# A change to a kernel

A Trainium2 kernel in raw Bass. Each change is traced through the code before it is run; then its result is given, and at the end why.

## The inputs

From the reference program:

~~~python
kernel_name = 'mk_flamingo_gated_d2_seqx_r8_2b9ef7'
~~~

The reference program's inputs, by name, type and shape:

~~~text
x: float32 [2, 512, 128]
ctx_1024: float32 [2, 77, 128]
mask_BxS2_bk0: bool [2, 77]
g_xattn: float32 [2]
g_ffn: float32 [2]
L0_xattn_Wq: float32 [128, 128]
L0_xattn_Wk: float32 [64, 128]
L0_xattn_Wv: float32 [128, 128]
L0_xattn_Wo: float32 [128, 128]
L0_xattn_lambda_q1: float32 [64]
L0_xattn_lambda_k1: float32 [64]
L0_xattn_lambda_q2: float32 [64]
L0_xattn_lambda_k2: float32 [64]
L0_ffn_Wr: float32 [128, 8]
L0_ffn_br: float32 [8]
L0_ffn_W1: float32 [8, 128, 512]
L0_ffn_b1: float32 [8, 512]
L0_ffn_W2: float32 [8, 512, 128]
L0_ffn_b2: float32 [8, 128]
L1_xattn_Wq: float32 [128, 1024]
L1_xattn_Wkv: float32 [128, 2048]
L1_xattn_Wo: float32 [1024, 128]
L1_xattn_bo: float32 [128]
L1_ffn_clip_x: float32 [1]
L1_ffn_clip_down: float32 [1]
L1_ffn_w_gate: float32 [352, 128]
L1_ffn_w_up: float32 [352, 128]
L1_ffn_w_down: float32 [128, 352]
~~~

## The kernel

This version passes the check below. Parts that the changes do not touch are left out, as marked.

~~~python
import math
from contextlib import ExitStack
import concourse.bass as bass
from concourse import mybir
F32 = mybir.dt.float32
F32R = mybir.dt.float32r
BF16 = mybir.dt.bfloat16
U8 = mybir.dt.uint8
ALU = mybir.AluOpType
ACT = mybir.ActivationFunctionType
AX = mybir.AxisListType.X
P = 128
B, N, D = 2, 512, 128
S = 77
T = B * N
NTILE = T // P
HD = D // 2
E, F = 8, 512
FT = F // P
H1, DH = 16, 64
INNER = H1 * DH
NI = INNER // P
HS = H1 * S
NB = -(-HS // P)
I = 352
IT = 3
ILAST = I - 2 * P
LAMBDA_INIT = 0.8 - 0.6 * math.exp(-0.3 * 12)
EPS = 1e-5
TOP_P = 0.8
QMAX = 127.0
MAGIC = 1.5 * 2.0 ** 23
NEG = -3.4028234663852886e38
CH_T0 = [0, 2, 5]
CH_NT = [2, 3, 3]
CAUSAL = S - N + 1
assert (N // P - 1) * P - 1 + CAUSAL <= 0, "rows before the last tile see no context token"
HG = [(0, 6), (6, 6), (12, 4)]
G3 = [(0, 3), (3, 3), (6, 2)]
EARLY = dict(ctxT=B * S, wkT2=2 * HD, wvT=D, woT=D, wq=D)
LATE = dict(b1T=E * FT, b2T=E, wr=E, gsc=6, br=E, bo=D, lam=4 * HD)
def ranges(widths):
    at, found = 0, {}
    for name, w in widths.items():
        found[name] = (at, at + w)
        at += w
    return found, at
def build(nc, x, early, late, mask, l1w_in, ffnw_in, experts, out):
    st = ExitStack()
    with st:
        def sb(name, shape, dt=F32):
            return st.enter_context(nc.sbuf_tensor(name, shape, dt))
        def sem(name):
            return st.enter_context(nc.semaphore(name))
        ps = st.enter_context(nc.psum_tensor("ps", [P, 8, 512], F32))
        gates_dram = nc.dram_tensor("gates_dram", (E, T), F32).ap()
        b1_dram = nc.dram_tensor("b1_dram", (E * FT, P), F32).ap()
        ident = sb("ident", [P, P])
        tie = sb("tie", [P, E, E])
        mhalf = sb("mhalf", [P, NTILE])
# ... lines 61 to 64 left out
        def of(t, at, name):
            return t[:, at[name][0]:at[name][1]]
# ... lines 67 to 86 left out
        VV = sb("VV", [S, B, 2, D])
# ... lines 88 to 105 left out
        G = sb("G", [P, 2, T])
# ... lines 107 to 126 left out
        VOT = sb("VOT", [P, B, H1 * S])
        VO = sb("VO", [P, B, NB, D])
# ... lines 129 to 131 left out
        SC = sb("SC", [P, B, H1, S])
        PR = sb("PR", [P, B, H1 * S])
        PT = sb("PT", [P, NB, P])
# ... lines 135 to 138 left out
        PTB = [PT, SC[:].rearrange("p b h s -> p (b h s)")[:, 0:NB * P].rearrange("p (j d) -> p j d", d=P)]
# ... lines 140 to 185 left out
        LAG = 2
        def nth(e, ft, ci):
            return 2 * (FT * e + ft) + ci + 1
        def h_slot(ft, ci):
            return (ft % 2) * 2 + ci
        def y_bank(slot, ci):
            return 4 + slot * 2 + ci
        def earlier(e, ft, back):
            m = ft - back
            return e + m // FT, m % FT, FT * e + m >= 0
        def tok(c):
            return CH_T0[c] * P, CH_NT[c] * P
        PVB = [(3, 0), (4, 1), (5, 2)]
        X2B = [3, 4, 5]
        SCB = [[2, 3, 4], [5, 6, 7]]
        VOU = [(b, j0, nj) for b in range(B) for j0, nj in ((0, 4), (4, 4), (8, 2))]
        VOB = [0, 1]
        GUB = 2
        XMB, HMB = 6, 0
        HQ_DVE, HQ_POOL = 0, 4
        PREP = ([("kT", a, n, 0) for a, n in G3] + [("A", a, n, par) for par in range(2) for a, n in G3]
                + [("vT", a, n, 0) for a, n in G3])
        VWORK = [("VOT", a, n, par) for par in range(2) for a, n in G3]
        def prep_copies(unit, bank, copy):
            kind, n0, cnt, par = unit
            if kind in ("kT", "vT"):
                dst = (kT1 if kind == "kT" else vT1)[:, n0:n0 + cnt, :]
                return copy(dst.rearrange("p i d -> p (i d)"), ps[:, bank, 0:cnt * B * S], 1.0)
            src = ps[:, bank, 0:cnt * B * S].rearrange("p (i b s) -> p i b s", b=B, s=S)
            dst = A1[:] if kind == "A" else VOT[:].rearrange("p b (h s) -> p b h s", s=S)
            dst = dst.rearrange("p b (i two) s -> p i two b s", two=2)[:, n0:n0 + cnt, par, :, :]
            return copy(dst, src, DH ** -0.5 if kind == "A" else 1.0)
        def vo_copies(v, copy):
            b, j0, nj = VOU[v]
            full = min(nj, HS // P - j0)
            last = copy(VO[:, b, j0:j0 + full, :].rearrange("p j d -> p (j d)"), ps[:, VOB[v % 2], 0:full * P], 1.0)
            if full < nj:
                w = HS % P
                last = copy(VO[0:w, b, j0 + full, :], ps[0:w, VOB[v % 2], full * P:(full + 1) * P], 1.0)
            return last
        def pt_copies_a(b, copy):
            dst, w = PTB[b], HS % P
            copy(dst[:, 0:4, :].rearrange("p j d -> p (j d)"), ps[:, 2, :], 1.0)
            if b == 0:
                copy(dst[:, 4:8, :].rearrange("p j d -> p (j d)"), ps[:, 3, :], 1.0)
            copy(dst[:, 8, :], ps[:, 4, 0:P], 1.0)
            return copy(dst[0:w, 9, :], ps[0:w, 4, P:2 * P], 1.0)
        def pt_copy_d(copy):
            return copy(PTB[1][:, 4:8, :].rearrange("p j d -> p (j d)"), ps[:, 3, :], 1.0)
# ... lines 235 to 244 left out
            def load_expert(e):
                if e >= 2:
                    eng.wait_ge(s["w2_split"], e - 1)
                    eng.wait_ge(s["w1_split"], e - 1)
                loaded = s[f"raw_loaded{e % 2}"]
                eng.dma_start(w1r[:, e % 2, :], experts[e, 0:1, 0:F].broadcast_to([P, F])).then_inc(loaded, 16)
                eng.dma_start(raw[:, e % 2, :], experts[e, :, :]).then_inc(loaded, 16)
            def load_gates(e):
                if e >= 2:
                    eng.wait_ge(s["y_mul"], 2 * (e - 1))
                eng.dma_start(G[:, e % 2, :], gates_dram[e:e + 1, :].broadcast_to([P, T])).then_inc(
                    s[f"g_loaded{e % 2}"], 16)
# ... lines 257 to 288 left out
        def _(eng):
            steps = [0]
            def step(ins):
                steps[0] += 1
                ins.then_inc(s["pool_step"], 1)
                eng.wait_ge(s["pool_step"], steps[0])
            def inv_root(c, n):
                t0, nt = CH_T0[c], CH_NT[c]
                eng.wait_ge(s["ve_ready"], n)
                eng.tensor_tensor(rstd[:, t0:t0 + nt], ve[:, t0:t0 + nt], mhalf[:, t0:t0 + nt], ALU.pow).then_inc(
                    s["rstd_ready"], 1)
            eng.memset(xm[:, :, 0:1], 1.0).then_inc(s["pool_const"], 1)
            step(eng.memset(mhalf[:], -0.5))
            step(eng.memset(ident[:], 0.0))
            eng.affine_select(out=ident[:], in_=ident[:], compare_op=ALU.not_equal, fill=1.0, base=0,
                              pattern=[[-1, P]], channel_multiplier=1).then_inc(s["pool_const"], 1)
            for c in range(3):
# ... lines 306 to 310 left out
            def fold(e):
                eng.wait_ge(s[f"raw_loaded{e % 2}"], 32 * (e // 2 + 1))
                w1 = raw[:, e % 2, 0:F]
                step(eng.tensor_tensor(w1, w1, w1r[:, e % 2, :], ALU.subtract))
                e0, _, row = [part for part in B1 if part[0] <= e][-1]
                eng.wait_ge(s["b1_loaded"], 48)
                eng.tensor_copy(raw[0:1, e % 2, 0:F], row[:, F * (e - e0):F * (e - e0 + 1)]).then_inc(s["w1_folded"], 1)
            def split_low(e):
                eng.wait_ge(s["whi_ready"], 2 * e + 1)
                if e >= 2:
                    eng.wait_ge(s["up_done"], nth(e - 2, FT - 1, 1))
                eng.tensor_tensor(w1lo[:, e % 2, :], raw[:, e % 2, 0:F], w1hi[:, e % 2, :].bitcast(F32),
                                  ALU.subtract).then_inc(s["w1_split"], 1)
                eng.wait_ge(s["whi_ready"], 2 * e + 2)
                if e >= 2:
                    eng.wait_ge(s["down_done"], nth(e - 2, FT - 1, 1))
                eng.tensor_tensor(w2lo[:, e % 2, :], raw[:, e % 2, F:], w2hi[:, e % 2, :].bitcast(F32),
                                  ALU.subtract).then_inc(s["w2_split"], 1)
            def inv_rms(c):
                t0, nt = CH_T0[c], CH_NT[c]
                eng.wait_ge(s["sq_ready"], c + 1)
                step(eng.tensor_scalar(ms[:, t0:t0 + nt], ss[:, t0:t0 + nt], 1.0 / D, EPS, ALU.mult, ALU.add))
                eng.tensor_tensor(rms[:, t0:t0 + nt], ms[:, t0:t0 + nt], mhalf[:, t0:t0 + nt], ALU.pow).then_inc(
                    s["rms_ready"], 1)
# ... lines 335 to 369 left out
            eng.wait_ge(s["shi_ready"], 1)
            half, it = divmod(HQ_POOL, IT)
            t = slice(half * 512, (half + 1) * 512)
            eng.tensor_scalar(hq[:, it, t], hq[:, it, t], shi[:], MAGIC, ALU.mult, ALU.add).then_inc(s["hqf_ready_p"], 1)
        @block.scalar
        def _(eng):
            eng.wait_ge(s["kv0_ready"], 1)
            eng.activation(kv0T[:].rearrange("p a b -> p (a b)"), ps[:, 7, 0:2 * B * S], ACT.Copy).then_inc(s["kv0_evac"], 1)
            eng.wait_ge(s["late_loaded"], 16)
            eng.activation(gth[:, 0:4], gsc[:, 0:4], ACT.Tanh)
            eng.activation(gth[:, 4:6], gsc[:, 4:6], ACT.Tanh, scale=0.5).then_inc(s["tanh_ready"], 1)
            eng.wait_ge(s["a0_ready"], 1)
            eng.activation(A0[:, :, 0, :], ps[:, 6, 0:B * S].rearrange("p (b s) -> p b s", b=B), ACT.Copy,
                           scale=HD ** -0.5).then_inc(s["a0_evac_a"], 1)
            def xt_evac(c):
                t0, w = tok(c)
                eng.wait_ge(s["xt_ready"], c + 1)
                eng.activation(xT[:, t0:t0 + w], ps[:, c, 0:w], ACT.Copy).then_inc(s["xt_evac"], 1)
            def exps(c):
                eng.wait_ge(s["nmx0_ready"], c + 1)
                for j in range(CH_NT[c]):
                    for h in range(2):
                        i = 2 * (CH_T0[c] + j) + h
                        last = eng.activation(E0[:, CH_T0[c] + j, h, :], ps[:, 3 + c, (2 * j + h) * S:(2 * j + h + 1) * S],
                                              ACT.Exp, bias=nmx0[:, i:i + 1], accum_out=se0[:, i:i + 1])
                last.then_inc(s["exp0_ready"], 1)
            def wt_evac(c):
                t0, nt = CH_T0[c], CH_NT[c]
                eng.wait_ge(s["wt_ready"], c + 1)
                eng.activation(wT[:, t0:t0 + nt, :].rearrange("p t d -> p (t d)"), ps[0:S, c, 0:nt * P],
                               ACT.Copy).then_inc(s["wt_evac"], 1)
            def squares(c):
                eng.wait_ge(s["pv_ready"], c + 1)
                for j in range(CH_NT[c]):
                    t = CH_T0[c] + j
                    last = eng.activation(sq[:, t, :], ps[:, PVB[c][0], j * D:(j + 1) * D], ACT.Square,
                                          accum_out=ss[:, t:t + 1])
                last.then_inc(s["sq_ready"], 1)
            def split_high(e):
                eng.wait_ge(s["w1_folded"], e + 1)
                if e >= 2:
                    eng.wait_ge(s["up_done"], nth(e - 2, FT - 1, 1))
                eng.activation(w1hi[:, e % 2, :], raw[:, e % 2, 0:F], ACT.Copy).then_inc(s["whi_ready"], 1)
                if e >= 2:
                    eng.wait_ge(s["down_done"], nth(e - 2, FT - 1, 1))
                eng.activation(w2hi[:, e % 2, :], raw[:, e % 2, F:], ACT.Copy).then_inc(s["whi_ready"], 1)
            def copy(dst, src, scale):
                return eng.activation(dst, src, ACT.Copy, scale=scale)
            def prep_evacs(lo, hi):
                for u in range(lo, hi):
                    if u % 2 == 0:
                        eng.wait_ge(s["prep_ready"], u + 1)
                        prep_copies(PREP[u], 6, copy).then_inc(s["pevac_a"], 1)
            for c in range(3):
                xt_evac(c)
            eng.activation(b1rows[:], ps[0:E * FT, 0, 2 * P:3 * P], ACT.Copy).then_inc(s["b1_evac"], 1)
            vvp = ps[0:S, 5, :].rearrange("p (b a d) -> p b a d", b=B, a=2)
            eng.activation(VV[:, :, 0, :], vvp[:, :, 0, :], ACT.Copy)
            eng.wait_ge(s["tgli_ready"], 1)
            eng.activation(VV[:, :, 1, :], vvp[:, :, 1, :], ACT.Copy, scale=tgli[0:S, :]).then_inc(s["vv_evac"], 1)
            eng.wait_ge(s["lam_summed"], 1)
            eng.activation(lam_e[:], lam_s[:], ACT.Exp).then_inc(s["lam_exp"], 1)
            exps(0)
            exps(1)
            prep_evacs(0, 3)
            wt_evac(0)
            exps(2)
            squares(0)
            wt_evac(1)
            prep_evacs(3, 5)
            squares(1)
            wt_evac(2)
            prep_evacs(5, 7)
            squares(2)
            prep_evacs(7, 9)
            split_high(0)
            split_high(1)
            for c in range(3):
                t0, w = tok(c)
                eng.wait_ge(s["x2t_ready"], c + 1)
                eng.activation(xhi[:, t0:t0 + w], ps[:, X2B[c], 0:w], ACT.Copy).then_inc(s["xhi_ready"], 1)
            for c in range(3):
                t0, w = tok(c)
                eng.wait_ge(s["xlo_ready"], c + 1)
                eng.activation(xT[:, t0:t0 + w], ps[:, X2B[c], 0:w], ACT.Copy).then_inc(s["xt2_evac"], 1)
            for e in range(E):
                for ft in range(FT):
                    for ci in range(2):
                        hs = h_slot(ft, ci)
                        eng.wait_ge(s["up_done"], nth(e, ft, ci))
                        e0, f0, there = earlier(e, ft, 2)
                        if there:
                            eng.wait_ge(s["down_done"], nth(e0, f0, ci))
                        eng.activation(hhi[:, hs, :], ps[:, hs, :], ACT.Relu).then_inc(s["hi_ready"], 1)
                    if (e, ft) == (0, 0):
                        prep_evacs(9, 12)
                    if (e, ft) == (0, 1):
                        eng.wait_ge(s["lgsub_ready"], 1)
                        eng.activation(pr[:], lg[:], ACT.Exp).then_inc(s["lgexp_ready"], 1)
                    if (e, ft) == (1, 1):
                        for i in range(2):
                            eng.wait_ge(s["gt_ready"], i + 1)
                            eng.activation(gateT[:, i * 512:(i + 1) * 512], ps[0:E, 6 + i, :], ACT.Copy).then_inc(
                                s["gt_evac"], 1)
                    if ft == 2 and 1 <= e < E - 1:
                        split_high(e + 1)
            for u, unit in enumerate(VWORK):
                eng.wait_ge(s["vw_ready"], u + 1)
                prep_copies(unit, u % 2, copy).then_inc(s["vw_evac"], 1)
            eng.wait_ge(s["wgu_ready"], 1)
            for n in range(2):
                last = eng.activation(wguT[:, n, :, :].rearrange("p t d -> p (t d)"), ps[:, 6 + n, 0:IT * P], ACT.Copy,
                                      bias=-MAGIC)
            last.then_inc(s["wgu_evac"], 1)
            eng.wait_ge(s["xt_ready"], 4)
            eng.activation(xT[:, 0:2 * P], ps[:, 5, 0:2 * P], ACT.Copy).then_inc(s["xt_evac"], 1)
            eng.wait_ge(s["vw_evac"], len(VWORK))
            for b in range(B):
                eng.activation(PR[:, b, :], VOT[:, b, :], ACT.Copy, scale=1.0 / S, accum_out=usum[:, b:b + 1]).then_inc(
                    s["usum_ready"], 1)
            def vo_evacs(lo, hi):
                for v in range(lo, hi):
                    eng.wait_ge(s["vo_ready"], v + 1)
                    vo_copies(v, copy).then_inc(s["vo_evac"], 1)
            eng.wait_ge(s["usum_ready"], B)
            for h in range(H1):
                if h == HG[-1][0]:
                    vo_evacs(0, 2)
                if h in [h0 for h0, nh in HG]:
                    eng.wait_ge(s["nmx1_ready"], [h0 for h0, nh in HG].index(h) + 1)
                last = eng.activation(PR[:, 0, h * S:(h + 1) * S], SC[:, 0, h, :], ACT.Exp, bias=nmx1[:, 0, h:h + 1],
                                      accum_out=se1[:, 0, h:h + 1])
            last.then_inc(s["exp1_ready"], 1)
            eng.wait_ge(s["u_ready"], 1)
            eng.activation(urow[:].rearrange("p b d -> p (b d)"), ps[:, 2, 0:B * P], ACT.Copy, scale=gth[:, 1:2]).then_inc(
                s["urow_evac"], 1)
            eng.wait_ge(s["nmx1_ready"], len(HG) + 1)
            eng.activation(PR[:, 1, :], SC[:, 1, :, :].rearrange("p h s -> p (h s)"), ACT.Exp).then_inc(s["exp1_ready"], 1)
            vo_evacs(2, 4)
            eng.wait_ge(s["pt_ready"], 1)
            pt_copies_a(0, copy).then_inc(s["pt_evac_a"], 1)
            vo_evacs(4, 6)
            eng.wait_ge(s["pt_ready"], 2)
            pt_copies_a(1, copy).then_inc(s["pt_evac_a"], 1)
            eng.wait_ge(s["wq_ready"], 1)
            eng.activation(wdT[:, 0:2, :].rearrange("p t d -> p (t d)"), ps[:, 5, 0:2 * P], ACT.Copy, bias=-MAGIC)
            eng.activation(wdT[0:ILAST, 2, :], ps[0:ILAST, 5, 2 * P:3 * P], ACT.Copy, bias=-MAGIC).then_inc(s["wq_evac"], 1)
            eng.wait_ge(s["sd_ready"], 1)
            eng.activation(sdg[:], ps[:, 5, 3 * P:4 * P], ACT.Copy, scale=gth[:, 3:4]).then_inc(s["sd_evac"], 1)
            eng.wait_ge(s["sxi_ready"], 1)
            eng.activation(xn[:, 4:8, :], xn[:, 4:8, :], ACT.Copy, scale=sxi[:], bias=MAGIC).then_inc(s["qf_a"], 1)
            for u in range(2 * IT):
                half, it = divmod(u, IT)
                rows = P if it < 2 else ILAST
                eng.wait_ge(s["gu_ready"], u + 1)
                if u >= 2:
                    eng.wait_ge(s["h_ready"], u - 1)
                eng.activation(sl[0:rows, u % 2, :], ps[0:rows, 2 * (u % 3) + GUB, :], ACT.Silu,
                               scale=gsx[0:rows, it:it + 1]).then_inc(s["sl_ready"], 1)
            eng.wait_ge(s["shi_ready"], 1)
            for u in range(2 * IT):
                if u not in (HQ_DVE, HQ_POOL):
                    half, it = divmod(u, IT)
                    rows = P if it < 2 else ILAST
                    hv = hq[0:rows, it, half * 512:(half + 1) * 512]
                    eng.activation(hv, hv, ACT.Copy, scale=shi[0:rows, :], bias=MAGIC).then_inc(s["hqf_ready"], 1)
            eng.wait_ge(s["out_ready"], 2)
            eng.dma_start(out.rearrange("b (t p) d -> p b t d", p=P)[:, 1, 0:3, :], xs[:, 5:8, :]).then_inc(
                s["out_stored"], 16)
        @block.tensor
        def _(eng):
            def tr(dst, src, n=P):
                return eng.transpose(dst, src, ident[0:n, 0:n])
            def mm(dst, lhsT, rhs, start=True, stop=True):
                return eng.matmul(dst, lhsT, rhs, start=start, stop=stop)
            eng.wait_ge(s["early_loaded"], 16)
            mm(ps[:, 7, 0:B * S], wkT2, ctxT)
            mm(ps[:, 7, B * S:2 * B * S], wvT, ctxT).then_inc(s["kv0_ready"], 1)
            for b in range(B):
                mm(ps[0:S, 5, b * 256:b * 256 + P], ctxT[:, b * S:(b + 1) * S], wvT)
            eng.wait_ge(s["kv0_evac"], 1)
            for h in range(2):
                mm(ps[:, 6 + h, 0:B * S], wq0_sb[h * HD:(h + 1) * HD, :], kv0T[h * HD:(h + 1) * HD, 0, :])
            for b in range(B):
                last = mm(ps[0:S, 5, b * 256 + P:b * 256 + 2 * P], kv0T[:, 1, b * S:(b + 1) * S], woT)
            last.then_inc(s["a0_ready"], 1)
            eng.wait_ge(s["pool_const"], 2)
            def transposes(c, bank, n, src):
                eng.wait_ge(s["xn_ready"], n)
                for j in range(CH_NT[c]):
                    last = tr(ps[:, bank, j * P:(j + 1) * P], src[:, CH_T0[c] + j, :])
                return last
            def batch(c, j):
                return j if c == 0 else c - 1
            def scores(c):
                eng.wait_ge(s["xt_evac"], c + 1)
                for j in range(CH_NT[c]):
                    t = CH_T0[c] + j
                    last = mm(ps[:, 3 + c, j * 2 * S:(j + 1) * 2 * S], xT[:, t * P:(t + 1) * P],
                              A0[:, batch(c, j), :, :].rearrange("p h s -> p (h s)"))
                last.then_inc(s["sc0_ready"], 1)
            def attend(c):
                eng.wait_ge(s["w_ready"], c + 1)
                for j in range(CH_NT[c]):
                    last = tr(ps[0:S, c, j * P:(j + 1) * P], Wt[:, CH_T0[c] + j, :])
                last.then_inc(s["wt_ready"], 1)
                prep(3 + c, 4 + c)
                eng.wait_ge(s["wt_evac"], c + 1)
                for a in range(2):
                    for j in range(CH_NT[c]):
                        last = mm(ps[:, PVB[c][a], j * P:(j + 1) * P], wT[:, CH_T0[c] + j, :], VV[:, batch(c, j), a, :])
                last.then_inc(s["pv_ready"], 1)
            def products(unit, bank):
                kind, n0, cnt, par = unit
                rows = slice(par * DH, (par + 1) * DH)
                for m in range(cnt):
                    i = n0 + m
                    dst = ps[:, bank, m * B * S:(m + 1) * B * S]
                    if kind in ("kT", "vT"):
                        o = (INNER if kind == "vT" else 0) + i * P
                        last = mm(dst, wkv1_sb[:, o:o + P], ctxT)
                    elif kind == "A":
                        last = mm(dst, wq1T[rows, i, :], kT1[rows, i, :])
                    else:
                        last = mm(dst, wo1_sb[rows, i, :], vT1[rows, i, :])
                return last
            def prep(lo, hi):
                for u in range(lo, hi):
                    if u == 0:
                        eng.wait_ge(s["l1wa_loaded"], 16)
                    if u == 3 * len(G3):
                        eng.wait_ge(s["l1wb_loaded"], 16)
                    if u == len(G3):
                        eng.wait_ge(s["pevac_a"], (u + 1) // 2)
                        eng.wait_ge(s["pevac_d"], u // 2)
                    elif u >= 2:
                        eng.wait_ge(s["pevac_a" if u % 2 == 0 else "pevac_d"], (u - 2) // 2 + 1)
                    products(PREP[u], 6 + u % 2).then_inc(s["prep_ready"], 1)
            def vwork(lo, hi):
                for u in range(lo, hi):
                    if u == 0:
                        eng.wait_ge(s["lo_ready"], nth(E - 1, 2, 1))
                    if u >= 2:
                        eng.wait_ge(s["vw_evac"], u - 1)
                    products(VWORK[u], u % 2).then_inc(s["vw_ready"], 1)
            eng.wait_ge(s["late_loaded"], 16)
            tr(ps[0:E * FT, 0, 2 * P:3 * P], b1T)
            for c in range(3):
                transposes(c, c, c + 1, xn).then_inc(s["xt_ready"], 1)
            eng.wait_ge(s["a0_evac_a"], 1)
            eng.wait_ge(s["a0_evac_d"], 1)
            scores(0)
            scores(1)
            eng.wait_ge(s["vv_evac"], 1)
            scores(2)
            prep(0, 3)
            for c in range(3):
                attend(c)
            prep(6, 7)
            eng.wait_ge(s["x1_ready"], 1)
            transposes(0, X2B[0], 4, xm).then_inc(s["x2t_ready"], 1)
            prep(7, 10)
            transposes(1, X2B[1], 5, xm).then_inc(s["x2t_ready"], 1)
            transposes(2, X2B[2], 6, xm).then_inc(s["x2t_ready"], 1)
            prep(10, 12)
            def up(e, ft):
                if ft == 0:
                    eng.wait_ge(s["w1_split"], e + 1)
                if e == 0 and ft < 2:
                    eng.wait_ge(s["x1_ready"], 3)
                    eng.wait_ge(s["xlo_ready"], 3)
                    if ft == 1:
                        eng.wait_ge(s["xt2_evac"], 3)
                e0, f0, there = earlier(e, ft, 2)
                wh, wl = w1hi[:, e % 2, ft * P:(ft + 1) * P], w1lo[:, e % 2, ft * P:(ft + 1) * P]
                for ci in range(2):
                    if there:
                        eng.wait_ge(s["lo_ready"], nth(e0, f0, ci))
                    t = slice(ci * 512, (ci + 1) * 512)
                    dst = ps[:, h_slot(ft, ci), :]
                    mm(dst, wh, xhi[:, t], True, False)
                    mm(dst, wh, xlo[:, t], False, False)
                    mm(dst, wl, xhi[:, t], False, True).then_inc(s["up_done"], 1)
            def down(e, ft):
                if ft == 0:
                    eng.wait_ge(s["w2_split"], e + 1)
                    if e >= 2:
                        eng.wait_ge(s["y_mul"], 2 * (e - 1))
                    if e == 1:
                        eng.wait_ge(s["gt_evac"], 2)
                wh, wl = w2hi[:, e % 2, ft * D:(ft + 1) * D], w2lo[:, e % 2, ft * D:(ft + 1) * D]
                for ci in range(2):
                    hs = h_slot(ft, ci)
                    dst = ps[:, y_bank(e % 2, ci), :]
                    eng.wait_ge(s["lo_ready"], nth(e, ft, ci))
                    mm(dst, wh, hhi[:, hs, :], ft == 0, False)
                    mm(dst, wh, hlo[:, hs, :], False, False)
                    mm(dst, wl, hhi[:, hs, :], False, ft == FT - 1).then_inc(s["down_done"], 1)
            for e in range(E):
                for ft in range(FT):
                    up(e, ft)
                    e0, f0, there = earlier(e, ft, LAG)
                    if there:
                        down(e0, f0)
                    if (e, ft) == (0, 1):
                        eng.wait_ge(s["pevac_d"], len(PREP) // 2)
                        eng.wait_ge(s["wr_ready"], 1)
                        for t in range(NTILE):
                            last = mm(ps[:, 7, t * E:(t + 1) * E], xT[:, t * P:(t + 1) * P], wr_sb[:])
                        last.then_inc(s["logit_ready"], 1)
                    if (e, ft) == (1, 1):
                        eng.wait_ge(s["gate_ready"], 1)
                        for t in range(NTILE):
                            last = tr(ps[0:E, 6 + t // 4, (t % 4) * P:(t % 4 + 1) * P], gate[:, t, :])
                            if t % 4 == 3:
                                last.then_inc(s["gt_ready"], 1)
            down(E - 1, FT - 2)
            vwork(0, 2)
            down(E - 1, FT - 1)
            vwork(2, 4)
            for half in range(2):
                eng.wait_ge(s["y_done"], 2 * (E - 1) + half + 1)
                for j in range(4):
                    t = 4 * half + j
                    last = tr(ps[:, 2 + half, j * P:(j + 1) * P], acc[:, t * P:(t + 1) * P])
                last.then_inc(s["acct_ready"], 1)
                vwork(4 + half, 5 + half)
            def vo(lo, hi):
                for v in range(lo, hi):
                    b, j0, nj = VOU[v]
                    if v < 2:
                        eng.wait_ge(s["vw_evac"], len(VWORK))
                    else:
                        eng.wait_ge(s["vo_evac"], v - 1)
                    for m in range(nj):
                        w = min(P, HS - (j0 + m) * P)
                        last = tr(ps[0:w, VOB[v % 2], m * P:(m + 1) * P], VOT[:, b, (j0 + m) * P:(j0 + m) * P + w])
                    last.then_inc(s["vo_ready"], 1)
            def transposed_probs(b):
                eng.wait_ge(s["pr_ready"], 2 * b + 1)
                if b == 1:
                    eng.wait_ge(s["pt_evac_a"], 1)
                for j in range(NB):
                    if j == HS // 2 // P:
                        eng.wait_ge(s["pr_ready"], 2 * b + 2)
                    w = min(P, HS - j * P)
                    last = tr(ps[0:w, 2 + j // 4, (j % 4) * P:(j % 4 + 1) * P], PR[:, b, j * P:j * P + w])
                last.then_inc(s["pt_ready"], 1)
            eng.wait_ge(s["wqf_ready"], 1)
            for n in range(2):
                for t in range(IT):
                    c = n * IT + t
                    last = tr(ps[:, 6 + n, t * P:(t + 1) * P], wqf[:, c * D:(c + 1) * D])
            last.then_inc(s["wgu_ready"], 1)
            transposes(0, 5, 7, xn).then_inc(s["xt_ready"], 1)
            eng.wait_ge(s["xt_evac"], 4)
            eng.wait_ge(s["x2_ready"], 3)
            for b in range(B):
                if b == 1:
                    eng.wait_ge(s["wgu_evac"], 1)
                for gi, (h0, nh) in enumerate(HG):
                    mm(ps[:, SCB[b][gi], 0:nh * S], xT[:, b * P:(b + 1) * P],
                       A1[:, b, h0:h0 + nh, :].rearrange("p h s -> p (h s)")).then_inc(s["sc1_ready"], 1)
            eng.wait_ge(s["usum_ready"], B)
            eng.wait_ge(s["sc1_masked"], 3)
            for b in range(B):
                last = mm(ps[:, 2, b * P:(b + 1) * P], usum[:, b:b + 1].broadcast_to([P, P]), ident[:])
            last.then_inc(s["u_ready"], 1)
            vo(0, 2)
            eng.wait_ge(s["sc1_masked"], 6)
            for t in range(IT):
                w = P if t < 2 else ILAST
                last = tr(ps[0:w, 5, t * P:(t + 1) * P], wqf[:, 6 * D + t * P:6 * D + t * P + w])
            last.then_inc(s["wq_ready"], 1)
            mm(ps[:, 5, 3 * P:4 * P], wsc[:, 6:7].broadcast_to([P, P]), ident[:]).then_inc(s["sd_ready"], 1)
            vo(2, 4)
            eng.wait_ge(s["urow_evac"], 1)
            transposed_probs(0)
            vo(4, 6)
            transposed_probs(1)
            eng.wait_ge(s["vo_evac"], len(VOU))
            for b in range(B):
                eng.wait_ge(s["pt_evac_a"], b + 1)
                if b == 1:
                    eng.wait_ge(s["pt_evac_d"], 1)
                for j in range(NB):
                    w = min(P, HS - j * P)
                    last = mm(ps[:, b, 0:P], PTB[b][0:w, j, :], VO[0:w, b, j, :], j == 0, j == NB - 1)
                last.then_inc(s["pv1_ready"], 1)
            def spread(dst, col):
                return mm(dst, col.broadcast_to([P, P]), ident[:])
            eng.wait_ge(s["wgu_evac"], 1)
            eng.wait_ge(s["wq_evac"], 1)
            eng.wait_ge(s["sd_evac"], 1)
            eng.wait_ge(s["x3_ready"], B)
            eng.wait_ge(s["xmx_ready"], 1)
            spread(ps[:, XMB, 0:P], xmx[:, 0:1])
            eng.wait_ge(s["xmx_ready"], 2)
            spread(ps[:, XMB, P:2 * P], xmx[:, 1:2]).then_inc(s["xmxa_ready"], 1)
            for half in range(2):
                eng.wait_ge(s["qf_d" if half == 0 else "qf_a"], 1)
                for j in range(4):
                    last = tr(ps[:, half, j * P:(j + 1) * P], xn[:, 4 * half + j, :])
                last.then_inc(s["qt_ready"], 1)
            for u in range(2 * IT):
                half, it = divmod(u, IT)
                rows = P if it < 2 else ILAST
                eng.wait_ge(s["q_ready"], half + 1)
                if u >= 3:
                    eng.wait_ge(s["h_ready"], u - 2)
                for n in range(2):
                    last = mm(ps[0:rows, 2 * (u % 3) + GUB + n, :], wguT[:, n, it, 0:rows], qT[:, half * 512:(half + 1) * 512])
                last.then_inc(s["gu_ready"], 1)
            eng.wait_ge(s["hmx_ready"], 1)
            spread(ps[:, HMB, 0:P], hmxr[:]).then_inc(s["hmxa_ready"], 1)
            for half in range(2):
                eng.wait_ge(s["hqb_ready"], IT * (half + 1))
                for t in range(4 * half, 4 * half + 4):
                    for it in range(IT):
                        rows = P if it < 2 else ILAST
                        last = mm(ps[:, half, (t % 4) * P:(t % 4 + 1) * P], hqb[0:rows, it, t * P:(t + 1) * P],
                                  wdT[0:rows, it, :], it == 0, it == IT - 1)
                last.then_inc(s["dn_ready"], 1)
        @block.vector
        def _(eng):
            steps = [0]
            def step(ins):
                steps[0] += 1
                ins.then_inc(s["dve_step"], 1)
                return steps[0]
            def after(n):
                eng.wait_ge(s["dve_step"], n)
            def norm_stats(c):
                t0, nt = CH_T0[c], CH_NT[c]
                for j in range(t0, t0 + nt):
                    last = eng.bn_stats(stats[:, j, :], xs[:, j, :])
                after(step(last))
                for j in range(t0, t0 + nt):
                    last = eng.bn_aggr(mv[:, j, :], stats[:, j, :])
                after(step(last))
                eng.tensor_scalar(ve[:, t0:t0 + nt], mv[:, t0:t0 + nt, 1], EPS, None, ALU.add).then_inc(s["ve_ready"], 1)
            def normalise(c, n, d0=0, dst=xn):
                eng.wait_ge(s["rstd_ready"], n)
                for j in range(CH_T0[c], CH_T0[c] + CH_NT[c]):
                    last = eng.tensor_scalar(dst[:, j, d0:], xs[:, j, d0:], mv[:, j, 0:1], rstd[:, j:j + 1],
                                             ALU.subtract, ALU.mult)
                return last
            def copy(dst, src, scale):
                if scale != 1.0:
                    return eng.tensor_scalar(dst, src, scale, None, ALU.mult)
                return eng.tensor_copy(dst, src)
            def prep_evacs(lo, hi):
                for u in range(lo, hi):
                    if u % 2 == 1:
                        eng.wait_ge(s["prep_ready"], u + 1)
                        prep_copies(PREP[u], 7, copy).then_inc(s["pevac_d"], 1)
            for c in range(3):
                eng.wait_ge(s[f"x_loaded{c}"], 16)
                norm_stats(c)
            for c in range(2):
                normalise(c, c + 1).then_inc(s["xn_ready"], 1)
            eng.wait_ge(s["late_loaded"], 16)
            after(step(eng.tensor_tensor(lam_pr[:], lam_in[:, 0:2, :], lam_in[:, 2:4, :], ALU.mult)))
            eng.tensor_reduce(lam_s[:], lam_pr[:], AX, ALU.add).then_inc(s["lam_summed"], 1)
            eng.wait_ge(s["tanh_ready"], 1)
            eng.tensor_scalar(sig127[:], gth[:, 4:6], 0.5 / QMAX, 0.5 / QMAX, ALU.mult, ALU.add)
            tbo_step = step(eng.tensor_scalar(tbo[:], bo_bc, gth[:, 1:2], None, ALU.mult))
            eng.tensor_scalar(tgli[:], gth[:, 0:1], 1.0 - LAMBDA_INIT, None, ALU.mult).then_inc(s["tgli_ready"], 1)
            eng.wait_ge(s["a0_ready"], 1)
            eng.tensor_scalar(A0[:, :, 1, :], ps[:, 7, 0:B * S].rearrange("p (b s) -> p b s", b=B), HD ** -0.5, None,
                              ALU.mult).then_inc(s["a0_evac_d"], 1)
            normalise(2, 3).then_inc(s["xn_ready"], 1)
            def row_max(c):
                nt = CH_NT[c]
                eng.wait_ge(s["sc0_ready"], c + 1)
                eng.tensor_reduce(nmx0[:, 2 * CH_T0[c]:2 * (CH_T0[c] + nt)],
                                  ps[:, 3 + c, 0:nt * 2 * S].rearrange("p (h s) -> p h s", s=S), AX, ALU.max,
                                  negate=True).then_inc(s["nmx0_ready"], 1)
            def weights(c):
                t0, nt = CH_T0[c], CH_NT[c]
                eng.wait_ge(s["exp0_ready"], c + 1)
                after(step(eng.reciprocal(rc0[:, 2 * t0:2 * (t0 + nt)], se0[:, 2 * t0:2 * (t0 + nt)])))
                ev = E0[:, t0:t0 + nt, :, :].rearrange("p t h s -> p (t h) s")
                after(step(eng.tensor_tensor(ev, ev, rc0[:, 2 * t0:2 * (t0 + nt)].unsqueeze(2).broadcast_to([P, 2 * nt, S]),
                                             ALU.mult)))
                eng.scalar_tensor_tensor(Wt[:, t0:t0 + nt, :], E0[:, t0:t0 + nt, 1, :], nlam[:],
                                         E0[:, t0:t0 + nt, 0, :], ALU.mult, ALU.add).then_inc(s["w_ready"], 1)
            def residual1(c):
                eng.wait_ge(s["rms_ready"], c + 1)
                for j in range(CH_NT[c]):
                    t = CH_T0[c] + j
                    last = eng.scalar_tensor_tensor(xs[:, t, :], ps[:, PVB[c][1], j * P:(j + 1) * P], rms[:, t:t + 1],
                                                    xs[:, t, :], ALU.mult, ALU.add)
                last.then_inc(s["x1_ready"], 1)
                eng.wait_ge(s["x1_ready"], c + 1)
                norm_stats(c)
            row_max(0)
            row_max(1)
            eng.wait_ge(s["lam_exp"], 1)
            after(step(eng.tensor_tensor(nlam[:], lam_e[:, 1:2], lam_e[:, 0:1], ALU.subtract)))
            after(step(eng.tensor_scalar(nlam[:], nlam[:], LAMBDA_INIT, None, ALU.subtract)))
            weights(0)
            row_max(2)
            prep_evacs(0, 3)
            weights(1)
            prep_evacs(3, 5)
            weights(2)
            residual1(0)
            prep_evacs(5, 7)
            residual1(1)
            normalise(0, 4, 1, xm).then_inc(s["xn_ready"], 1)
            residual1(2)
            prep_evacs(7, 9)
            normalise(1, 5, 1, xm).then_inc(s["xn_ready"], 1)
            def low_input(c):
                t0, w = tok(c)
                eng.wait_ge(s["xhi_ready"], c + 1)
                eng.tensor_tensor(xlo[:, t0:t0 + w], ps[:, X2B[c], 0:w], xhi[:, t0:t0 + w].bitcast(F32),
                                  ALU.subtract).then_inc(s["xlo_ready"], 1)
            normalise(2, 6, 1, xm).then_inc(s["xn_ready"], 1)
            prep_evacs(9, 10)
            for c in range(3):
                low_input(c)
            prep_evacs(10, 12)
            eng.wait_ge(s["wr0_loaded"], 16)
            after(step(eng.tensor_tensor(wr_sb[:], wr_in, wr0[:], ALU.subtract)))
            eng.tensor_copy(wr_sb[0:1, :], br_bc[0:1, :]).then_inc(s["wr_ready"], 1)
            pk = pr[:].unsqueeze(2).broadcast_to([P, NTILE, E, E])
            pe_ = pr[:].unsqueeze(3).broadcast_to([P, NTILE, E, E])
            def router(part):
                if part == 1:
                    eng.wait_ge(s["logit_ready"], 1)
                    logits = ps[:, 7, 0:NTILE * E].rearrange("p (t e) -> p t e", e=E)
                    after(step(eng.tensor_reduce(lmx[:], logits, AX, ALU.max)))
                    eng.tensor_tensor(lg[:], logits, lmx[:].unsqueeze(2).broadcast_to([P, NTILE, E]),
                                      ALU.subtract).then_inc(s["lgsub_ready"], 1)
                if part == 2:
                    eng.wait_ge(s["lgexp_ready"], 1)
                    after(step(eng.tensor_reduce(lsum[:], pr[:], AX, ALU.add)))
                    after(step(eng.reciprocal(lmx[:], lsum[:])))
                    after(step(eng.tensor_tensor(pr[:], pr[:], lmx[:].unsqueeze(2).broadcast_to([P, NTILE, E]), ALU.mult)))
                    eng.wait_ge(s["pool_const"], 3)
                    after(step(eng.tensor_tensor(dif[:], pk, pe_, ALU.subtract)))
                    after(step(eng.tensor_tensor(dif[:], dif[:], tie[:].unsqueeze(1).broadcast_to([P, NTILE, E, E]),
                                                 ALU.is_gt)))
                if part == 3:
                    after(step(eng.tensor_tensor(dif[:], dif[:], pk, ALU.mult)))
                    after(step(eng.tensor_reduce(cum[:], dif[:], AX, ALU.add)))
                    after(step(eng.tensor_tensor(lone[:], cum[:], pr[:], ALU.is_le)))
                    after(step(eng.scalar_tensor_tensor(cum[:], cum[:], TOP_P, lone[:], ALU.is_lt, ALU.max)))
                    eng.tensor_tensor(gate[:], cum[:], pr[:], ALU.mult).then_inc(s["gate_ready"], 1)
            def ffn_scales():
                eng.wait_ge(s["ffnw_loaded"], 16)
                eng.tensor_reduce(wmx[:, 0:6], wf_raw[:, 0:6 * D].rearrange("p (c d) -> p c d", d=D), AX, ALU.max,
                                  apply_absolute_value=True)
                after(step(eng.tensor_reduce(wmx[:, 6:7], wf_raw[:, 6 * D:], AX, ALU.max, apply_absolute_value=True)))
                after(step(eng.tensor_scalar(wsc[:], wmx[:], 1.0 / QMAX, None, ALU.mult)))
                eng.reciprocal(winv[:], wsc[:]).then_inc(s["wmx_ready"], 1)
            def take_y(e, ci):
                eng.wait_ge(s[f"g_loaded{e % 2}"], 16 * (e // 2 + 1))
                eng.wait_ge(s["down_done"], nth(e, FT - 1, ci))
                if e >= 1:
                    eng.wait_ge(s["y_done"], 2 * (e - 1) + ci + 1)
                eng.scalar_tensor_tensor(ytmp[:, ci, :], ps[:, y_bank(e % 2, ci), :], b2T[:, e:e + 1],
                                         G[:, e % 2, ci * 512:(ci + 1) * 512], ALU.add, ALU.mult).then_inc(s["y_mul"], 1)
                t = slice(ci * 512, (ci + 1) * 512)
                eng.wait_ge(s["y_mul"], 2 * e + ci + 1)
                eng.tensor_tensor(acc[:, t], acc[:, t], ytmp[:, ci, :], ALU.add).then_inc(s["y_done"], 1)
            eng.wait_ge(s["acc_zero"], 1)
            for e in range(E):
                for ft in range(FT):
                    for ci in range(2):
                        hs = h_slot(ft, ci)
                        eng.wait_ge(s["hi_ready"], nth(e, ft, ci))
                        eng.scalar_tensor_tensor(hlo[:, hs, :], ps[:, hs, :], 0.0, hhi[:, hs, :].bitcast(F32),
                                                 ALU.max, ALU.subtract).then_inc(s["lo_ready"], 1)
                    if e == 0:
                        router(ft)
                    if (e, ft) == (1, 2):
                        ffn_scales()
                    if e == 1 and ft == FT - 1:
                        take_y(0, 0)
                        take_y(0, 1)
                    if e >= 2 and ft in (1, 2):
                        take_y(e - 1, ft - 1)
            for ci in range(2):
                take_y(E - 1, ci)
            for n, (t0, t1) in enumerate(((0, 2), (2, 4), (4, 8))):
                eng.wait_ge(s["acct_ready"], 1 if t1 <= 4 else 2)
                eng.scalar_tensor_tensor(xs[:, t0:t1, :], ps[:, 2 + t0 // 4, (t0 % 4) * P:(t0 % 4 + t1 - t0) * P].rearrange(
                    "p (t d) -> p t d", d=D), gth[:, 2:3], xs[:, t0:t1, :], ALU.mult, ALU.add).then_inc(s["x2_ready"], 1)
# ... lines 961 to 967 left out
            def masked(b, gi):
                h0, nh = HG[gi]
                eng.wait_ge(s["sc1_ready"], 3 * b + gi + 1)
                eng.tensor_tensor(SC[:, b, h0:h0 + nh, :], ps[:, SCB[b][gi], 0:nh * S].rearrange("p (h s) -> p h s", s=S),
                                  maskadd[:, b, :].unsqueeze(1).broadcast_to([P, nh, S]), ALU.add).then_inc(
                    s["sc1_masked"], 1)
            def normalised_probs(b):
                eng.wait_ge(s["exp1_ready"], b + 1)
                after(step(eng.reciprocal(rc1[:, b, :], se1[:, b, :])))
                for h0 in (0, H1 // 2):
                    prv = PR[:, b, :].rearrange("p (h s) -> p h s", s=S)[:, h0:h0 + H1 // 2, :]
                    eng.tensor_tensor(prv, prv, rc1[:, b, h0:h0 + H1 // 2].unsqueeze(2).broadcast_to([P, H1 // 2, S]),
                                      ALU.mult).then_inc(s["pr_ready"], 1)
# ... lines 981 to 1027 left out
            def largest(u):
                half, it = divmod(u, IT)
                rows = P if it < 2 else ILAST
                eng.wait_ge(s["h_ready"], u + 1)
                return step(eng.tensor_reduce(hmx[0:rows, u:u + 1], hq[0:rows, it, half * 512:(half + 1) * 512], AX, ALU.max,
                                              apply_absolute_value=True))
            for u in range(2 * IT):
# ... lines 1035 to 1037 left out
                eng.wait_ge(s["sl_ready"], u + 1)
                eng.scalar_tensor_tensor(hv, ps[0:rows, 2 * (u % 3) + GUB + 1, :], gsx[0:rows, 3 + it:4 + it],
                                         sl[0:rows, u % 2, :], ALU.mult, ALU.mult).then_inc(s["h_ready"], 1)
                if u >= 1:
# ... lines 1042 to 1052 left out
            def h_part(u):
                half, it = divmod(u, IT)
                return slice(0, P if it < 2 else ILAST), it, slice(half * 512, (half + 1) * 512)
            def clipped_below(u, n):
                after(n)
                h = hqb[h_part(u)]
                eng.tensor_scalar(h, h, -QMAX - 1.0, None, ALU.max).then_inc(s["hqb_ready"], 1)
# ... lines 1060 to 1082 left out
def kernel(**inputs):
# ... lines 1084 to 1088 left out
    def rows(v):
        v = v.reshape(1, -1)
        return _np.broadcast_to(v, (P, v.shape[1]))
    def tiles(w):
        return w.reshape(-1, P, w.shape[1]).transpose(1, 0, 2).reshape(P, -1)
    def padded(w):
        return tiles(_np.concatenate([w, _np.ones((IT * P - I, D), w.dtype)]))
# ... lines 1096 to 1114 left out
    for name, v in sent.items():
        v = _np.ascontiguousarray(v)
        arrays[f"in_{name}"] = v
        args.append(nc.dram_tensor(f"in_{name}", v.shape, _mybir.dt.from_np(v.dtype), kind="ExternalInput").ap())
    args.append(nc.dram_tensor("out_0", (B, N, D), F32, kind="ExternalOutput").ap())
# ... lines 1120 to 1123 left out
~~~

## The check

Each version is built for the chip and then run in the instruction-level simulator with its race detector on. The run must end, and the outputs must be finite and agree with the reference within bounds. A version can fail by a data race, a semaphore race, a deadlock, NaN or inf, wrong values, a read of memory that it has not written, or a refusal by the build. The simulator fills memory that was never written with NaN and refuses most reads of bytes that still belong to an earlier tile.

## Change 1, to the kernel above

~~~diff
--- before.py
+++ after.py
@@ -542,6 +542,9 @@
                 return eng.transpose(dst, src, ident[0:n, 0:n])
             def mm(dst, lhsT, rhs, start=True, stop=True):
                 return eng.matmul(dst, lhsT, rhs, start=start, stop=stop)
+            def keep_running(n, bank):
+                for _ in range(n):
+                    mm(ps[:, bank, 0:64], ident[:], ident[:, 0:64])
             eng.wait_ge(s["early_loaded"], 16)
             mm(ps[:, 7, 0:B * S], wkT2, ctxT)
             mm(ps[:, 7, B * S:2 * B * S], wvT, ctxT).then_inc(s["kv0_ready"], 1)
@@ -628,8 +631,11 @@
             prep(6, 7)
             eng.wait_ge(s["x1_ready"], 1)
             transposes(0, X2B[0], 4, xm).then_inc(s["x2t_ready"], 1)
-            prep(7, 10)
+            prep(7, 9)
+            keep_running(8, 0)
+            prep(9, 10)
             transposes(1, X2B[1], 5, xm).then_inc(s["x2t_ready"], 1)
+            keep_running(11, 0)
             transposes(2, X2B[2], 6, xm).then_inc(s["x2t_ready"], 1)
             prep(10, 12)
             def up(e, ft):
@@ -764,8 +770,10 @@
             eng.wait_ge(s["x3_ready"], B)
             eng.wait_ge(s["xmx_ready"], 1)
             spread(ps[:, XMB, 0:P], xmx[:, 0:1])
+            keep_running(8, 0)
             eng.wait_ge(s["xmx_ready"], 2)
             spread(ps[:, XMB, P:2 * P], xmx[:, 1:2]).then_inc(s["xmxa_ready"], 1)
+            keep_running(5, 0)
             for half in range(2):
                 eng.wait_ge(s["qf_d" if half == 0 else "qf_a"], 1)
                 for j in range(4):
@@ -775,13 +783,17 @@
                 half, it = divmod(u, IT)
                 rows = P if it < 2 else ILAST
                 eng.wait_ge(s["q_ready"], half + 1)
+                if u >= 4:
+                    keep_running(4, 0)
                 if u >= 3:
                     eng.wait_ge(s["h_ready"], u - 2)
                 for n in range(2):
                     last = mm(ps[0:rows, 2 * (u % 3) + GUB + n, :], wguT[:, n, it, 0:rows], qT[:, half * 512:(half + 1) * 512])
                 last.then_inc(s["gu_ready"], 1)
+            keep_running(20, 0)
             eng.wait_ge(s["hmx_ready"], 1)
             spread(ps[:, HMB, 0:P], hmxr[:]).then_inc(s["hmxa_ready"], 1)
+            keep_running(14, 0)
             for half in range(2):
                 eng.wait_ge(s["hqb_ready"], IT * (half + 1))
                 for t in range(4 * half, 4 * half + 4):
~~~

### Trace

1. The hunks in the diff's order.
- Hunk 1 defines `keep_running(n, bank)`: n matmuls with `ident[:]` stationary and `ident[:, 0:64]` moving, into `ps[:, bank, 0:64]`, with start and stop both True. No semaphore is touched.
- Hunk 2 splits `prep(7, 10)` into `prep(7, 9)` and `prep(9, 10)`, puts 8 matmuls into bank 0 between them, and puts 11 more into bank 0 before `transposes(2, ...)`.
- Hunk 3 puts 8 into bank 0 between the two XMB spreads and 5 into bank 0 after the second.
- Hunk 4 puts 4 into bank 0 at u = 4 and u = 5 of the gate/up loop, 20 into bank 0 after that loop, and 14 into bank 0 after the HMB spread.

2. Operands of `keep_running`. `ident` is a [128, 128] F32 SBUF tensor, and the output is 64 fp32 columns, 256 bytes of one 2 KiB bank. K is 128 and M is 128, so all four quadrants are written. The existing `spread` already uses `ident[:]` as an fp32 moving operand, and `tr` uses it as the identity, so type and placement are legal. The Pool queue writes `ident` by memset and then by `affine_select`, the latter carrying the second `pool_const` increment. The tensor queue passes `eng.wait_ge(s["pool_const"], 2)` before its first transpose, far ahead of every call. Reading `ident` is therefore ordered.

3. Accumulation flags. Each added matmul starts a group, so it clears the written-bits of bank 0 across all four quadrants. Is an accumulation group open in bank 0 at any call? The groups that use bank 0 are `up` (ft even, ci 0), the pv1 product for b = 0, and `dn` for half 0. None of the calls falls inside one: hunk 2 precedes `up(0, 0)`, hunk 3 follows the pv1 loop, and hunk 4 precedes the dn loop. No partial sum is lost.

4. Hunk 2, first call. The split leaves the `prep` sequence 7, 8, 9 unchanged, with the same banks 6 + u % 2 and the same waits. Who last used bank 0? `xt_evac(0)` read it, `b1rows` read columns 256:384 of it, `wt_evac(0)` read it, and then `attend(0)` wrote pv into it, because `PVB[0]` is (3, 0). The reader of that pv is `residual1(0)` on the vector queue: `ps[:, PVB[c][1], j * P:(j + 1) * P]` for j = 0 and 1, with `last.then_inc(s["x1_ready"], 1)`. The tensor queue passes `eng.wait_ge(s["x1_ready"], 1)` before `transposes(0, X2B[0], 4, xm)`, hence before the 8 matmuls. The vector queue is strict FIFO, so the increment on j = 1 also covers j = 0. The older ACT reads precede `wt_evac(0)` on the ACT queue, which the tensor queue waited for in `attend(0)`.

5. Hunk 2, second call. Between `x1_ready` 1 and `up(0, 0)`, does another engine touch bank 0? The x2 transposes go to `X2B = [3, 4, 5]`, prep uses 6 and 7, `residual1(1)` and `residual1(2)` read banks 1 and 2, and `squares` read 3, 4 and 5. Bank 0 is idle. `up(0, 0)` then writes it with a started group on the same queue, and matmuls start and complete in program order, so the ident data is replaced before the Relu waits for `up_done`.

6. Hunk 3. Before these calls bank 0 holds the pv1 product `ps[:, b, 0:P]` with b = 0. Its consumer lies in left-out lines 981 to 1027. The wait that bears on it is `eng.wait_ge(s["x3_ready"], B)`, passed before the first spread; x3 is the residual formed from pv1. On the printed lines bank 0 is released here. The spreads use XMB = 6, so the 8 matmuls between them harm neither spread's columns. The 5 that follow precede `tr(ps[:, half, ...])` for half 0, which rewrites all 512 columns of bank 0 in queue order.

7. Hunk 4, inside the loop. Gate/up banks are 2 * (u % 3) + 2 + n: u = 0 gives 2 and 3, u = 1 gives 4 and 5, u = 2 gives 6 and 7, u = 3 gives 2 and 3, u = 4 gives 4 and 5, u = 5 gives 6 and 7. Bank 0 is not among them. It holds the transposed q of half 0, which is read to form `qT`. At u = 4, half is 1, and `eng.wait_ge(s["q_ready"], half + 1)` has required `q_ready` 2 before the call. The evacuating lines are left out, but the matmuls of u = 0 read `qT[:, 0:512]` after `q_ready` 1, so by then half 0 had left bank 0. The calls at u = 4 and 5 close on that wait.

8. Hunk 4, the 20 after the loop. Bank 0 still has no pending reader, and the next writer is `spread(ps[:, HMB, 0:P], hmxr[:])` on the same queue, with a started matmul. These 20 are harmless.

9. Hunk 4, the 14 after the spread. `XMB, HMB = 6, 0`, so the spread writes bank 0, columns 0:128, and carries `.then_inc(s["hmxa_ready"], 1)`. The next instructions on the tensor queue are 14 matmuls into `ps[:, 0, 0:64]`. Does anything hold them until the spread has been read? Between the spread and the first of them there is no `wait_ge`; the next one is `eng.wait_ge(s["hqb_ready"], IT * (half + 1))`, after all 14. In the old code that wait kept the dn matmuls off bank 0 until hqb had been produced from the scale, and thus until the spread had been consumed.

10. Who reads the spread? The reading line is among the left-out lines between 1042 and 1082. The semaphore exists to announce the spread, ACT's printed body contains no `hmxa_ready` wait, and the Trainium skill's PSUM page says GpSimd and DMA cannot reach PSUM. That leaves the vector queue, which must read `ps[:, HMB, 0:P]` to derive `shi` and raise `shi_ready`. It can only start once `hmxa_ready` is 1, exactly when the tensor engine goes on to overwrite columns 0:64.

11. Could the reader be safe by touching only columns 64:128? The spread distributes one value per partition along all 128 columns, and a maximum over partitions needs them all. Even disjoint columns would share the bank and the quadrants, and the Trainium skill's PSUM page says a TensorE write beside a VectorE access to the same bank and quadrant is a collision, at any address. No column choice closes it.

12. What would follow numerically: columns 0:64 would hold identity zeros and ones in place of the partition maxima, so a late read could give too small a scale. That is the same fault's later effect. The unordered pair exists on every schedule, so the race detector meets it before any output is compared. No wait is added or removed, so there is no cycle and no changed semaphore count.

13. Weighing. Hunks 2 and 3, the loop calls and the 20 matmuls close on `x1_ready`, `x3_ready`, `q_ready` and queue order. The 14 matmuls after the HMB spread write bank 0 with nothing ordering them against the vector read of that spread. The forecast is a data race on PSUM bank 0, ranked above wrong values.

Verdict before the run: it fails with a data race (chance of passing: 3 in 100).

### Result

The version failed with a data race.

~~~text
PsumBankConflict: PSUM bank conflict (core 0): DVE READ(ps) and the earlier PE WRITE(ps) both use PSUM bank 0, partitions 0-31, and nothing orders them: the earlier instruction is PE instruction #686 and engine DVE is only synchronized with PE instructions through #676.
Prior Instruction I-1606 :  PE Matmult out=[dt.float32@ps_set:[[4096, 128], [1, 64]]] in=[dt.float32@ident_set:[[128, 128], [1, 64]], dt.float32@ident_set:[[128, 128], [1, 128]]] start_tensor_calc=True stop_tensor_calc=True tile_size=(128, 128) tile_position=(0, 0) 
Current Instruction I-2194 : DVE TensorReduce wait:S[hmxa_ready]>=1 out=[dt.float32@hmxa_set:[[1, 128], [1, 1]]] in=[dt.float32@ps_set:[[4096, 128], [1, 128]]] op=AluOpType.max axis=AxisListType.X  update:S[dve_step]++1
~~~

## Trying a fix

Step 9 found this fault. The DVE TensorReduce into `hmxa_set` waits only for `hmxa_ready`, which covers PE through #676. PE #686, an `ident` matmul of `keep_running(14, 0)`, writes bank 0 beyond that point. Those matmuls need an idle bank; bank 1 is released by `q_ready` 2.

~~~diff
--- before.py
+++ after.py
@@ -794,5 +794,5 @@
             eng.wait_ge(s["hmx_ready"], 1)
             spread(ps[:, HMB, 0:P], hmxr[:]).then_inc(s["hmxa_ready"], 1)
-            keep_running(14, 0)
+            keep_running(14, 1)
             for half in range(2):
                 eng.wait_ge(s["hqb_ready"], IT * (half + 1))
~~~

The 14 matmuls leave the spread's bank 0 alone. Bank 1 last held the transposed half 1, and the tensor queue passed `q_ready` 2 before reading `qT[:, 512:1024]`. The next printed use is the down product of half 1, later in the same queue and started afresh. No semaphore changes. The remaining risk is a left-out reader of bank 1, or a second conflict at another call that the first hid; both look unlikely. Chance of passing: 93 in 100.

The patched version passed the check.

The run confirms that bank 1 takes the 14 matmuls without a conflict; the patched version was not run on a chip. The patch cures the fault, adds no wait and keeps every added matmul. That `q_ready` 2 releases bank 1 rests on an evacuation in left-out lines, inferred from the printed reads of `qT`. Placing the 14 after the first `hqb_ready` wait would also order them, but would leave the wait itself unfilled.

## Why change 1 failed

The deciding rule, from the Trainium skill's PSUM page, is that a TensorE write and a VectorE read of one bank and quadrant need an order between them. A signal on the spread orders only work up to the spread. Before the change, the next writer of bank 0 was the `dn` product, held by `eng.wait_ge(s["hqb_ready"], IT * (half + 1))`.

A chip could be harmed: the page says that two such accesses at the same time raise an error and mostly give wrong reads, and a reduce that comes late would also lose columns 0:64.

The trace in hindsight. Step 9 decided it, finding no wait between the spread and the 14 matmuls; step 11 rightly closed the escape by columns. Step 10 inferred the reader, which lies in left-out lines, and its 128 columns, and the message confirms both. Steps 6 and 7 rested on left-out evacuations behind `x3_ready` and `q_ready`. The patched version keeps those calls and passes, so the check found no conflict there. Step 12's wrong values were not seen, since the race stopped the run first.

To carry over. When filler matmuls are added after a PE write that signals another engine, check that the filler does not share a PSUM bank and quadrant with the data just handed over, unless a wait puts the filler after the read, since the signal covers only work up to its own instruction.
